# A change to a kernel

A Trainium2 kernel in raw Bass. Each change is traced through the code before it is run; then its result is given, and at the end why.

## The inputs

From the reference program:

~~~python
kernel_name = 'mk_conv_seq_d4_conv_nchw256_r2_3ae6a3'
~~~

The reference program's inputs, by name, type and shape:

~~~text
x: float32 [4, 128, 96, 96]
L0_conv_mag_w: float32 [128, 128]
L0_conv_mag_b: float32 [128]
L0_conv_phase_w: float32 [256, 256]
L0_conv_phase_b: float32 [256]
L0_conv_mag_gamma: float32 [128]
L0_conv_mag_beta: float32 [128]
L0_conv_mag_mean: float32 [128]
L0_conv_mag_var: float32 [128]
L0_conv_phase_gamma: float32 [256]
L0_conv_phase_beta: float32 [256]
L0_conv_phase_mean: float32 [256]
L0_conv_phase_var: float32 [256]
L0_conv_alpha: float32 [1]
L1_conv_cv1_w: float32 [64, 128]
L1_conv_cv1_b: float32 [64]
L1_conv_scale_w: float32 [1, 64, 1, 1]
L1_conv_in_proj_w: float32 [128, 64]
L1_conv_conv_w: float32 [64, 1, 3, 3]
L1_conv_conv_b: float32 [64]
L1_conv_x_proj_w: float32 [4, 10, 64]
L1_conv_dt_w: float32 [4, 64, 8]
L1_conv_dt_b: float32 [4, 64]
L1_conv_A_logs: float32 [256, 1]
L1_conv_Ds: float32 [256]
L1_conv_ln_g: float32 [64]
L1_conv_ln_b: float32 [64]
L1_conv_out_proj_w: float32 [64, 64]
L1_conv_cv2_w: float32 [128, 64]
L1_conv_cv2_b: float32 [128]
L2_conv_cpe1_w: float32 [128, 1, 3, 3]
L2_conv_cpe1_b: float32 [128]
L2_conv_n1_g: float32 [128]
L2_conv_n1_b: float32 [128]
L2_conv_inproj_w: float32 [128, 128]
L2_conv_inproj_b: float32 [128]
L2_conv_actproj_w: float32 [128, 128]
L2_conv_actproj_b: float32 [128]
L2_conv_dwc_w: float32 [128, 1, 3, 3]
L2_conv_dwc_b: float32 [128]
L2_conv_qk_w: float32 [128, 256]
L2_conv_qk_b: float32 [256]
L2_conv_lepe_w: float32 [128, 1, 3, 3]
L2_conv_lepe_b: float32 [128]
L2_conv_outproj_w: float32 [128, 128]
L2_conv_outproj_b: float32 [128]
L2_conv_cpe2_w: float32 [128, 1, 3, 3]
L2_conv_cpe2_b: float32 [128]
L2_conv_n2_g: float32 [128]
L2_conv_n2_b: float32 [128]
L2_conv_fc1_w: float32 [128, 512]
L2_conv_fc1_b: float32 [512]
L2_conv_fc2_w: float32 [512, 128]
L2_conv_fc2_b: float32 [128]
L3_conv_weight: float32 [128, 128, 3, 3]
~~~

## The kernel

This version passes the check below. Parts that the changes do not touch are left out, as marked.

~~~python
from contextlib import ExitStack
import numpy as np
import concourse.bass as bass
from concourse import mybir
F32 = mybir.dt.float32
BF16 = mybir.dt.bfloat16
ACT = mybir.ActivationFunctionType
ALU = mybir.AluOpType
ds = bass.ds
P = 128
CM = 64
ROWS = 8
HALF = ROWS // 2
BANK = 512
CREDIT = 3
QUERY = 6
AHEAD = 5
HEADS = 8
RANK = 8
EPS = 1e-5
TAPS = [(0, 0), (0, -1), (0, 1), (-1, 0), (1, 0), (-1, -1), (-1, 1), (1, -1), (1, 1)]
# ... lines 22 to 32 stand in the diff
    deepest = max(lag for lag, _ in stages)
    def step(t, parity, whole):
        for lag, stage in stages:
            if whole or 0 <= t - lag < count:
                stage(t - lag, (parity - lag) % 2)
    start = min(deepest + 1, count)
    pairs = 0 if unrolled else (count - 1 - start) // 2
    for t in range(start):
        step(t, t % 2, False)
    if pairs >= 2:
        with eng.Fori(0, pairs, 1) as k:
            for u in range(2):
                step(2 * k + (start + u), (start + u) % 2, True)
        start += 2 * pairs
    for t in range(start, count + deepest):
        step(t, t % 2, False)
def chained(eng, count, stages):
    deepest = max(lag for lag, _ in stages)
    def step(t):
        for lag, stage in stages:
            if 0 <= t - lag < 2 * count:
                stage((t - lag) // count, (t - lag) % count, (t - lag) % 2)
    for t in range(deepest + 2):
        step(t)
    for sweep, (start, stop) in enumerate(((deepest + 2, count), (count + deepest + 2, 2 * count))):
        pairs = (stop - start) // 2
        if pairs >= 2:
            with eng.Fori(0, pairs, 1) as k:
                for u in range(2):
                    for lag, stage in stages:
                        stage(sweep, 2 * k + (start + u - lag - sweep * count), (start + u - lag) % 2)
            start += 2 * pairs
        for t in range(start, stop + deepest + (2 if sweep == 0 else 0)):
            step(t)
def overlapped(eng, count, runs, static=()):
    def blocks(t):
        return [[t - start - lag for lag, _ in stages] for start, stages in runs]
    def active(t):
        found = []
        for n, bs in enumerate(blocks(t)):
            if any(0 <= b < count for b in bs):
                if n in static or not all(1 <= b <= count - 2 for b in bs):
                    return None
                found.append(n)
        return found
    stop = max(start + max(lag for lag, _ in stages) for start, stages in runs) + count
    t = 0
    while t < stop:
        inside, pairs = active(t), 0
        while inside and t + 2 * pairs + 1 < stop and active(t + 2 * pairs) == inside == active(t + 2 * pairs + 1):
            pairs += 1
        if pairs >= 2:
            with eng.Fori(0, pairs, 1) as k:
                for u in range(2):
                    for n in inside:
                        start, stages = runs[n]
                        for lag, stage in stages:
                            stage(2 * k + (t + u - start - lag), (t + u - start - lag) % 2)
            t += 2 * pairs
            continue
        for bs, (start, stages) in zip(blocks(t), runs):
            for b, (lag, stage) in zip(bs, stages):
                if 0 <= b < count:
                    stage(b, b % 2)
        t += 1
def build(nc, t, out):
    B, _, S, _ = t["x"].shape
    NB = S // ROWS
    N = S * S
    BLK = ROWS * S
    HC = HALF * S
# ... lines 104 to 117 left out
    with ctx:
# ... lines 119 to 145 left out
        def mat(name, cols=P, rows=P, dt=F32):
            names[name] = sb("m_" + name, [rows, cols], dt)
            return names[name]
        ident = mat("ident")
        cen128 = mat("cen128")
        avg128 = mat("avg128")
        avg64 = mat("avg64")
# ... lines 153 to 157 left out
        same_half = mat("same_half")
# ... lines 159 to 162 left out
        cen64 = mat("cen64", CM)
# ... lines 164 to 178 left out
        groups = {"fc1_b": 4, "taps": 36, "l1taps": 6, "l1_D": 4, "fc1_o": 4, "q_bs": 4, "q_b1": 2, "q_nb": 2}
        at, width = {}, 0
        for name in HOST_COLS + CHIP_COLS:
            at[name] = width
            width += groups[name] if name in groups else 1
        host_width = at[CHIP_COLS[0]]
        cols = sb("cols", [P, width])
        def col(name, n=0, rows=slice(0, P)):
            return cols[rows, at[name] + n:at[name] + n + 1]
# ... lines 188 to 199 left out
        def signal(name, owner):
            s = sem(name)
            block_signals.append((s, owner))
# ... lines 203 to 220 left out
        for d in "fr":
            c_sets.append({k: signal(f"c{d}_{k}", o) for k, o in (
# ... lines 223 to 269 left out
        f2_z = signal("f2_z", "a")
        f2_num = signal("f2_num", "p")
        f2_phiz = signal("f2_phiz", "v")
        f2_centre = signal("f2_centre", "a")
        f2_conv = signal("f2_conv", "p")
        f2_lepe = signal("f2_lepe", "v")
        f2_ta = signal("f2_ta", "g")
        f2_out = signal("f2_out", "p")
        f2_t2 = signal("f2_t2", "v")
        f2_tab = [sem(f"f2_tab{n}") for n in range(2)]
        v_stored = sem("v_stored")
        x_stored = [sem(f"x_stored{n}") for n in range(2)]
        x_shifted = [sem(f"x_shifted{n}") for n in range(2)]
        ti_stored = [sem(f"ti_stored{n}") for n in range(2)]
        ti_shifted = [sem(f"ti_shifted{n}") for n in range(2)]
        shift_begun = sem("shift_begun")
        rows_seen = sem("rows_seen")
        side_taps = sem("side_taps")
        v_shifted = [sem(f"v_shifted{n}") for n in range(2)]
        g_fc1 = signal("g_fc1", "p")
        g_gelu = signal("g_gelu", "a")
        g_fc2 = signal("g_fc2", "p")
        g_x3 = signal("g_x3", "v")
        g_tap7 = signal("g_tap7", "v")
        g_t = signal("g_t", "v")
        g_yc = signal("g_yc", "p")
        g_sq = signal("g_sq", "a")
        g_var = signal("g_var", "p")
        g_log = signal("g_log", "a")
        g_rstd = signal("g_rstd", "a")
        g_tn = signal("g_tn", "v")
        g_sign = signal("g_sign", "a")
        h_mm = signal("h_mm", "p")
        h_scale = signal("h_scale", "a")
        h_store = [sem(f"h_store{n}") for n in range(2)]
        borders = sem("borders")
        tap_done = [sem(f"tap_done{n}") for n in range(CHAIN)]
        l0_steps = sem("l0_steps")
        l0_join = sem("l0_join")
        setup_steps = sem("setup_steps")
        def credit(eng, owner):
            for s, o in block_signals:
                if o == owner:
                    eng.sem_inc(s, CREDIT * (4 if s is g_fc1 or s is g_gelu else 1))
            for n, s in enumerate(tap_done):
                if owner == ("a" if n == 0 else "v"):
                    eng.sem_inc(s, CREDIT)
        def all_done(eng, i, *signals):
            eng.wait_ge(ready, 1)
            for s in signals:
                k = 4 if s is g_fc1 or s is g_gelu else 1
                eng.wait_ge(s, i * (NB * k) + (NB + CREDIT) * k)
        G_ALL = (g_fc1, g_gelu, g_fc2, g_x3, g_sign)
        rhs_l1 = R[0][0:CM, 0:2 * CM]
        cv1 = R[0][0:CM, 256:384]
        opj2 = R[0][0:CM, 384:512]
        cv2T = R[0][0:CM, 512:640]
        cv2Ts = R[0][0:CM, 640:768]
        xp_r = R[1][0:RANK, 0:4 * P]
        dt_r = R[1][0:RANK, 512:512 + 4 * P]
        bc_r = R[1][0:2, 1024:1024 + 4 * P]
        half_ones = R[1][0:2, 1536:1664]
        ones_row = R[1][0:1, 1664:1792]
        kb_row = R[1][0:1, 1792:1920]
        w3_nat = R[2][:, 0:9 * P]
        w3_T = R[2][:, 9 * P:18 * P]
        reptaps = {c: R[3][:, 12 * n:12 * n + 12] for n, c in enumerate(shifted)}
        shift_mask = R[3][:, 64:96]
        raw_in = R[3][:, 128:256]
# ... lines 339 to 345 stand in the diff
            (rhs_l1, t["inprojT"]),
            (cv1, t["cv1_w"]), (opj2[:, 0:64], t["out_proj"]), (opj2[:, 64:128], t["out_proj"]), (cv2T, t["cv2T"]),
            (raw_in, t["inproj_w"]), (raw_act, t["actproj_w"]), (raw_fc1, t["fc1_w"]),
            (fc2[:, :].rearrange("p (j o) -> p j o", j=4), t["fc2_w"].rearrange("(j p) o -> p j o", p=P)),
            (w_q[:, :], t["qk_w"][:, 0:P]), (w_k[:, :], t["qk_w"][:, P:2 * P]),
            (w_out[:, :], t["outproj_w"]), (kb_row, t["kb_row"]), (half_ones, t["c_half"]),
            (w3_nat, t["w3_nat"]), (w3_T, t["w3_T"]),
            (cols[:, 0:host_width], t["cols"]),
        ]
        for j in range(2):
# ... lines 356 to 361 stand in the diff
                loads.append((reptaps[conv][32 * q:32 * q + 32, :].rearrange("c (j w) -> c j w", j=4),
                              t["cols"].rearrange("(j c) n -> c j n", j=4)[:, :, c0:c0 + 3]))
        below = slice(at["l1taps"] + 3, at["l1taps"] + 6)
        late_loads = [(cols[CM:P, below], t["cols"][0:CM, below])]
        for k in range(4):
            lo, hi = P * k + CM * (k % 2), P * k + CM * (k % 2) + CM
            late_loads.append((xp_r[:, lo:hi], t["x_proj"][k, 0:RANK, :]))
            late_loads.append((dt_r[:, lo:hi], t["dt_wT"][k]))
        for sweep in range(2):
            for half in range(2):
                for what in range(2):
                    c0 = P * (2 * sweep + what) + CM * half
                    late_loads.append((bc_r[half:half + 1, c0:c0 + CM],
                                       t["x_proj"][2 * sweep + half, RANK + what:RANK + what + 1, :]))
        def by_row(ap):
            return ap.rearrange("p (r w) -> p r w", w=S)
        def is_first(b):
            return isinstance(b, int) and b == 0
        def following(b):
            return b if isinstance(b, int) and b == NB - 1 else b + 1
        def kcs(p):
            return R[3][:, (2 + 2 * p) * BLK:(4 + 2 * p) * BLK].rearrange("p (n c) -> p n c", n=NT)
        def tok_table(p, which):
            v = region_tile(3, 6 + p).rearrange("p (s n j) -> p s n j", s=2, n=NT)[:, which]
            return v.unsqueeze(3).broadcast_to((P, NT, CM, 2))
        def by_pairs(ap):
            return ap.rearrange("p n (j e) -> p n j e", e=2)
        def by_tile(ap):
            return ap.rearrange("p (n c) -> p n c", n=NT)
        def signs():
            return R[0][:, :].bitcast(BF16)[:, SP * SP:2 * SP * SP].rearrange("p (h w) -> p h w", w=SP)
        def pad_rows(k, b, parts, up=0):
            return padded(k)[parts, ds(ROWS * b + (1 - up), ROWS), 1:1 + S].rearrange("p (a r) w -> p a r w", a=2)
        def token_psum(p):
            v = psum[:, 5 - 3 * p:8 - 3 * p, :].rearrange("p a c -> p (a c)")[:, 0:NT * 2 * P]
            return v.rearrange("p (n c) -> p n c", c=2 * P)
        def shifted_rows(p):
            return work[:, 6 * BLK + p * REP:6 * BLK + (p + 1) * REP]
        def quarter(n):
            return R[2][:, n * QUARTER:(n + 1) * QUARTER]
        x_tile = [region_tile(2, p) for p in range(2)]
        pair_sum = [R[2][:, (8 + 2 * p) * QUARTER:(10 + 2 * p) * QUARTER] for p in range(2)]
        quad_sum = [quarter(12 + p) for p in range(2)]
        low_pos = [quarter(14 + p) for p in range(2)]
        low_wide = [R[2][:, (16 + 2 * p) * QUARTER:(18 + 2 * p) * QUARTER] for p in range(2)]
        high = [R[2][:, 5 * BLK + p * 9 * S:5 * BLK + (p + 1) * 9 * S].rearrange("p (r w) -> p r w", w=S)
                for p in range(2)]
        hs_pos = [R[2][:, (30 + 4 * p) * QUARTER:(34 + 4 * p) * QUARTER] for p in range(2)]
        hs_neg = [R[2][:, (38 + 4 * p) * QUARTER:(42 + 4 * p) * QUARTER] for p in range(2)]
        low_neg = [quarter(46 + p) for p in range(2)]
        out_low = R[2][:, 48 * QUARTER:50 * QUARTER]
        def scanned(eng, i, sweep, key, b, back):
            if sweep == 1 and isinstance(b, int) and b < back:
                eng.wait_ge(c_sets[0][key], done(i, NB - back + b))
            else:
                eng.wait_ge(c_sets[sweep][key], done(i, b - back))
        def sweep_block(sweep, b):
            return b if sweep == 0 else b * (-1) + (NB - 1)
        block = ctx.enter_context(nc.Block())
        @block.sync
        def _(sp):
            for dst, src in loads:
                sp.dma_start(dst, src).then_inc(setup_loaded, 16)
            sp.wait_ge(setup_vec, 1)
            sp.wait_ge(setup_loaded, 16 * len(loads))
            for dst, src in late_loads:
                sp.dma_start(dst, src).then_inc(late_loaded, 16)
            for p in range(2):
                sp.sem_inc(h_store[p], 16)
# ... lines 431 to 580 left out
        def _(a):
            credit(a, "a")
            a.wait_ge(setup_loaded, 16 * len(loads))
            a.wait_ge(setup_vec, 2)
            a.activation(col("root"), col("mag_var"), ACT.Sqrt, bias=col("eps"))
            a.activation(col("root2"), col("ph_var"), ACT.Sqrt, bias=col("eps"))
            a.activation(w3[:, :], w3_T, ACT.Sign)
            a.activation(w3_nat, w3_nat, ACT.Abs, accum_out=col("w3_s"))
            a.activation(col("l1_A0"), col("l1_A0"), ACT.Exp)
            a.activation(col("l1_A1"), col("l1_A1"), ACT.Exp).then_inc(setup_act, 1)
# ... lines 591 to 602 left out
            def silu_z(i):
                def stage(b, p):
# ... lines 605 to 607 left out
                    for half, up in ((slice(0, CM), 0), (slice(CM, P), 1)):
                        a.activation(pad_rows(3, b, half, up=up), rows_of(pair(3))[0:CM], ACT.Identity,
# ... lines 610 to 615 left out
            def scale_out(i, bank):
                def stage(b, p):
                    a.wait_ge(h_mm, done(i, b))
                    a.wait_ge(h_store[p], landed(i, b, p))
                    a.activation(halves(tile(p)), pair(bank(p)), ACT.Copy, scale=col("w3_s")).then_inc(h_scale, 1)
                return stage
            def conv_run(i):
                def silu_u(b, p):
                    a.wait_ge(b_mm, done(i, b))
                    a.activation(halves(flat(2, b)[0:CM]), pair(2 * p)[0:CM], ACT.Silu, bias=col("l1_cb", rows=slice(0, CM)))
                    turned = R[2][CM:P, 0:N].rearrange("p (w h) -> p h w", h=S)[:, ds(ROWS * b, ROWS), :]
                    a.activation(turned.rearrange("p (a r) w -> p a r w", a=2), rows_of(pair(2 * p))[CM:P], ACT.Silu,
                                 bias=col("l1_cb", rows=slice(CM, P))).then_inc(b_act, 1)
                return [(3, silu_u)]
            def middle(i, following_runs):
                def soft(sweep, b, p):
# ... lines 632 to 640 left out
                    a.activation(tile(p), tile(p), ACT.Ln, bias=col("one")).then_inc(c["log"], 1)
# ... lines 642 to 659 left out
                def root(b, p):
                    a.wait_ge(d_var, done(i, b))
                    a.activation(tile(p)[:, 0:HC], psum[:, 4, 0:HC], ACT.Ln, bias=col("eps")).then_inc(d_log, 1)
# ... lines 663 to 666 left out
                norm_run = [(0, turned), (2, root), (1, squares)]
# ... lines 668 to 678 left out
                def root(b, p):
                    a.wait_ge(e1["var"], done(i, b))
                    a.activation(halves(tile(2 + p)), pair(6), ACT.Ln, bias=col("eps")).then_inc(e1["log"], 1)
# ... lines 682 to 690 left out
                cpe1_run = [(0, cpe1_centre), (3, root), (2, squares)]
                def silu_act(b, p):
                    a.wait_ge(e2_mm, done(i, b))
                    a.activation(halves(flat(2, b)), pair(4), ACT.Silu, bias=col("act_o")).then_inc(e2_act, 1)
# ... lines 695 to 723 left out
                def query_exp(b, p):
                    a.wait_ge(f2_q, done(i, b))
                    a.wait_ge(f2_phi, done(i, b - 2))
                    for j in range(2):
                        last = a.activation(region_tile(3, 8 + p)[:, HC * j:HC * (j + 1)], psum[:, QUERY + j, 0:HC], ACT.Relu,
                                            scale=-1.0, bias=col("q_nb", j))
# ... lines 730 to 735 left out
                def reciprocal(b, p):
                    a.wait_ge(f2_den, done(i, b))
                    a.activation(pair(2), pair(2), ACT.Ln, bias=col("tiny")).then_inc(f2_log, 1)
# ... lines 739 to 752 left out
                def g_root(b, p):
                    a.preload_act_table_set("natural_log_exp_and_others")
                    a.wait_ge(g_var, done(i, b))
                    a.activation(halves(tile(2 + p)), pair(6), ACT.Ln, bias=col("eps")).then_inc(g_log, 1)
# ... lines 757 to 778 left out
        def _(pe):
            credit(pe, "p")
            pe.wait_ge(setup_vec, 3)
            pe.wait_ge(setup_loaded, 16 * len(loads))
# ... lines 783 to 791 left out
            pe.matmul(psum[:, 3, 0:1], rhs_l1, col("l1_cv1b", rows=slice(0, CM)), start=True, stop=True)
# ... lines 793 to 798 left out
            def product(bank, terms):
                for s in range(2):
                    for n, (weights, moving) in enumerate(terms):
# ... lines 802 to 810 left out
            def shifted_taps(conv, bank, p, fresh):
                rows = shifted_rows(p).rearrange("p (j r w) -> p j r w", j=4, w=SP)
                for dw in range(3):
                    for j in range(4):
                        for s in range(2):
                            c0, half = P * dw + 32 * j, slice(CM * s, CM * s + CM)
                            last = pe.matmul(psum[32 * j:32 * j + 32, bank + s, 0:HC], shifted[conv][half, c0:c0 + 32],
                                             rows[half, j, :, dw:dw + S], start=(fresh and dw == 0), stop=(dw == 2))
# ... lines 819 to 834 left out
            def l3(i, bank, lag):
                def stage(b, p):
# ... lines 837 to 841 left out
                    for s in range(2):
                        for n, (dh, dw) in enumerate(TAPS):
# ... lines 844 to 849 left out
            def conv_run(i):
                def l1_conv(b, p):
# ... lines 852 to 855 left out
                    for n in range(3):
                        for s in range(2):
                            half = slice(CM * s, CM * s + CM)
                            rows = padded(3)[half, ds(ROWS * b + (2 + (HALF - 1) * s), HALF), n:n + S]
                            pe.matmul(psum[:, 2 * p + s, 0:HC], lower[n][half, :], rows, start=(n == 0), stop=False)
                    pe.wait_ge(b_taps[2], done(i, b))
                    for s in range(2):
                        last = pe.matmul(psum[:, 2 * p + s, 0:HC], same_half[:, :], static(tile(6 + p))(s), start=False,
# ... lines 864 to 866 left out
            def middle(i, following_runs):
# ... lines 868 to 881 left out
                def yc(b, p):
# ... lines 883 to 885 left out
                    for s in range(2):
                        last = pe.matmul(psum[CM * s:CM * s + CM, 2 * p, 0:HC], cen64[:, :], static(tile(4 + p))(s),
                                         start=True, stop=True)
                    last.then_inc(d_yc, 1)
                def var(b, p):
                    pe.wait_ge(d_sq, done(i, b))
                    pe.wait_ge(d_log, done(i, b - 1))
                    pe.matmul(psum[:, 4, 0:HC], avg64[:, :], tile(p)[:, 0:HC], start=True, stop=True).then_inc(d_var, 1)
                def l1_out(b, p):
# ... lines 895 to 897 left out
                    for s in range(2):
                        half = slice(CM * s, CM * s + CM)
                        last = pe.matmul(psum[:, 6 + s, 0:HC], w_l1out[half, :], flat(1, b)[half, 0:HC], start=True, stop=True)
# ... lines 901 to 909 left out
                def centre(b, p):
                    pe.wait_ge(e1["t"], done(i, b))
                    pe.wait_ge(e1["tn"], done(i, b - 2))
                    product(2 + 2 * p, [(cen128, image_rows(1, b))]).then_inc(e1["yc"], 1)
                def var(b, p):
# ... lines 915 to 920 left out
                    product(6, [(avg128, static(tile(2 + p)))]).then_inc(e1["var"], 1)
# ... lines 922 to 942 left out
                def keys(b, p):
# ... lines 944 to 951 left out
                    for n in range(NT):
                        tokens = region_tile(3, p)[:, P * n:P * (n + 1)]
                        pe.matmul(kin[:, n, 0:P], tokens, w_k[:, :], start=True, stop=True)
                        last = pe.transpose(kin[:, n, P:2 * P], tokens, ident[:, :])
# ... lines 956 to 963 left out
                def kv_sum(b, p):
# ... lines 965 to 982 left out
                    for n in range(NT):
# ... lines 984 to 986 left out
                        last = pe.matmul(psum[32 * j:32 * j + 32, 1, 0:P], avg128[:, 0:32],
# ... lines 988 to 994 left out
                pe.matmul(psum[:, 5, 0:P], acc[:, 0:P], ident[:, :], start=True, stop=True)
                pe.matmul(psum[:, 5, P:2 * P], acc[:, P:2 * P], ident[:, :], start=True, stop=True)
                pe.matmul(psum[:, 4, 300:301], acc[:, 2 * P:3 * P], col("part"), start=True, stop=True)\
                    .then_inc(kv_pe, 1)
                pe.wait_ge(kv_vec, i * 4 + 2)
                pe.matmul(psum[:, 0, 0:P], ident[:, :], turned[:, 0:P], start=True, stop=False)
# ... lines 1001 to 1013 left out
                def attend(b, p):
                    pe.wait_ge(f2_qc, done(i, b))
                    pe.wait_ge(f2_qs, done(i, b))
                    pe.wait_ge(f2_lepe, done(i, b - 1))
                    pe.sem_inc(shift_begun, 1)
                    for which, weights in enumerate((kv, kv_rot)):
                        for j in range(2):
                            for s in range(2):
                                half = slice(CM * s, CM * s + CM)
                                last = pe.matmul(psum[CM * j:CM * j + CM, 4 + s, 0:HC], weights[half, CM * j:CM * j + CM],
                                                 static(region_tile(3, 4 + 2 * which + p)[half])(j), start=(which == 0),
                                                 stop=False)
                    last.then_inc(f2_num, 1)
                def convolve(b, p):
                    pe.wait_ge(v_shifted[p], i * (32 * NB) + (b * 32 + (64 - 32 * p)))
                    pe.sem_inc(shift_begun, 1)
                    shifted_taps("lepe", 4, p, False).then_inc(f2_conv, 1)
                def project(b, p):
                    pe.wait_ge(f2_ta, done(i, b))
                    pe.wait_ge(f2_t2, done(i, b - 1))
                    product(0, [(w_out, static(tile(2 + p)))]).then_inc(f2_out, 1)
                pipelined(pe, NB, [(2, attend), (2, convolve), (3, project), (0, next_query), (0, denominator)], unrolled=True)
                def g_centre(b, p):
                    pe.wait_ge(g_t, done(i, b))
                    pe.wait_ge(g_tn, done(i, b - 1))
                    product(2, [(cen128, flat_rows(3, b))]).then_inc(g_yc, 1)
                def g_variance(b, p):
                    pe.wait_ge(g_sq, done(i, b))
                    pe.wait_ge(g_log, done(i, b - 1))
                    product(6, [(avg128, static(tile(2 + p)))]).then_inc(g_var, 1)
                def up(j):
                    def stage(b, p):
                        if j == 0:
                            if is_first(b):
                                pe.wait_ge(f2_t2, done(i, NB - 1))
                            pe.wait_ge(g_tn, done(i, b))
                        pe.wait_ge(g_gelu, steps(i, b, 4, 4 * CREDIT + j))
                        product(0, [(fc1[:, P * j:P * (j + 1)], flat_rows(2, b))]).then_inc(g_fc1, 1)
                    return stage
                def down(j):
                    def stage(b, p):
                        if j == 0:
                            pe.wait_ge(g_x3, done(i, b - 1))
                        pe.wait_ge(g_gelu, steps(i, b, 4, 4 * CREDIT + j + 1))
                        for s in range(2):
                            last = pe.matmul(psum[:, 4 + s, 0:HC], fc2[:, P * j:P * (j + 1)], static(tile(4 + j))(s),
                                             start=(j == 0), stop=(j == 3))
                        if j == 3:
                            last.then_inc(g_fc2, 1)
                    return stage
                mlp = [(3, up(0)), (4, down(3)), (3, up(1)), (2, g_centre), (3, up(2)), (2, g_variance),
                       (3, down(0)), (3, up(3)), (3, down(1)), (3, down(2))]
                overlapped(pe, NB, [(0, mlp)] + following_runs, static=(2,))
            overlapped(pe, NB, [(0, [(3, xz(0)), (0, l0(0))]), (NB, conv_run(0))], static=(1,))
            with pe.Fori(0, B - 1, 1) as i:
                middle(i, [(15, [(3, xz(i + 1)), (0, l0(i + 1)), (0, l3(i, lambda p: 5, 1))]), (15 + NB, conv_run(i + 1))])
            middle(B - 1, [])
            pipelined(pe, NB, [(0, l3(B - 1, lambda p: 5 * p, 2))])
        @block.vector
        def _(v):
            credit(v, "v")
            count = [0]
            def link(ins):
                count[0] += 1
                ins.then_inc(setup_steps, 1)
                v.wait_ge(setup_steps, count[0])
            v.memset(xp_r, 0.0)
            v.memset(dt_r, 0.0)
            link(v.memset(bc_r, 0.0))
            v.memset(ones_row, 1.0).then_inc(setup_vec, 1)
            v.wait_ge(setup_loaded, 16 * len(loads))
# ... lines 1085 to 1090 stand in the diff
            link(v.tensor_scalar(cv2Ts, cv2T, col("l1_scale", rows=slice(0, CM)), None, ALU.mult))
            v.memset(col("spare"), 0.0).then_inc(setup_vec, 1)
            v.wait_ge(setup_act, 1)
            for name, root_name in (("mag", "root"), ("ph", "root2")):
                link(v.reciprocal(col(root_name), col(root_name)))
                link(v.tensor_tensor(col(name + "_s"), col(name + "_gamma"), col(root_name), ALU.mult))
                link(v.tensor_tensor(col(name + "_o"), col(name + "_b"), col(name + "_mean"), ALU.subtract))
                link(v.tensor_tensor(col(name + "_o"), col(name + "_o"), col(name + "_s"), ALU.mult))
                link(v.tensor_tensor(col(name + "_o"), col(name + "_o"), col(name + "_beta"), ALU.add))
                link(v.tensor_scalar(col(name + "_ns"), col(name + "_s"), -1.0, None, ALU.mult))
                link(v.tensor_scalar(col(name + "_no"), col(name + "_o"), -1.0, None, ALU.mult))
            v.tensor_scalar(col("nalpha"), col("alpha"), -1.0, None, ALU.mult)
            for n in range(2):
                v.tensor_scalar(col(f"l1_A{n}"), col(f"l1_A{n}"), -1.0, None, ALU.mult)
            v.tensor_scalar(col("w3_s"), col("w3_s"), 1.0 / (9 * P), None, ALU.mult)
            for j in range(2):
                v.tensor_scalar(col("q_b1", j), col("q_bs", 2 * j), 1.0, None, ALU.add)
                v.tensor_scalar(col("q_nb", j), col("q_bs", 2 * j), -1.0, None, ALU.mult)
                v.memset(kmean[j][:, :], 0.0)
            for conv in ("cpe1", "cpe2"):
                v.tensor_scalar(tap_weight(conv, (0, 0)), tap_weight(conv, (0, 0)), 1.0, None, ALU.add)
            link(v.reduce_sum(col("Dsum"), cols[:, at["l1_D"]:at["l1_D"] + 4], mybir.AxisListType.X))
            link(v.tensor_tensor(shift_mask[:, :], ident[:, 0:32], ident[:, 32:64], ALU.add))
            link(v.tensor_tensor(shift_mask[:, :], shift_mask[:, :], ident[:, 64:96], ALU.add))
            link(v.tensor_tensor(shift_mask[:, :], shift_mask[:, :], ident[:, 96:128], ALU.add))
            for conv in shifted:
                for dw in range(3):
                    for j in range(4):
                        c0 = P * dw + 32 * j
                        v.tensor_scalar(shifted[conv][:, c0:c0 + 32], shift_mask[:, :], reptaps[conv][:, 3 * j + dw:3 * j + dw + 1],
                                        None, ALU.mult)
            v.tensor_scalar(w_in[:, :], raw_in, col("n1_g"), None, ALU.mult)
            v.tensor_scalar(w_act[:, :], raw_act, col("n1_g"), None, ALU.mult)
            v.tensor_scalar(fc1[:, :], raw_fc1, col("n2_g"), None, ALU.mult)
            v.wait_ge(setup_pe, 1)
            v.wait_ge(late_loaded, 16 * len(late_loads))
            for n in range(3):
                v.tensor_scalar(lower[n][:, :], same_half[:, :], col("l1taps", 3 + n), None, ALU.mult)
            v.tensor_copy(w_xz[:, :], psum[:, 0, 0:128])
            v.tensor_copy(w_l1out[:, :], psum[:, 0, 256:384])
            v.tensor_copy(kbias[:, :], psum[:, 0, 384:512])
            for n in range(2):
                v.tensor_copy(w_dt[n][:, :], psum[:, 1, P * n:P * (n + 1)])
                v.tensor_copy(w_B[n][:, :], psum[:, 2, 2 * P * n:2 * P * n + P])
                v.tensor_copy(w_C[n][:, :], psum[:, 2, 2 * P * n + P:2 * P * (n + 1)])
            v.tensor_copy(col("xz_b"), psum[:, 3, 0:1])
            v.tensor_tensor(col("in_o"), psum[:, 3, 2:3], col("in_b"), ALU.add)
            v.tensor_tensor(col("act_o"), psum[:, 3, 3:4], col("act_b"), ALU.add)
            v.tensor_tensor(cols[:, at["fc1_o"]:at["fc1_o"] + 4], psum[:, 3, 4:8], cols[:, at["fc1_b"]:at["fc1_b"] + 4], ALU.add)
            link(v.memset(R[0][:, :], 0.0))
            v.sem_inc(ready, 1)
            def begin(i, over):
                def split(b, p):
                    xr = x_tile[p].rearrange("p (r w) -> p r w", w=S)
                    pairs = pair_sum[p].rearrange("p (r w) -> p r w", w=S // 2)
                    quads = quad_sum[p].rearrange("p (r w) -> p r w", w=S // 2)
                    wide = low_wide[p].rearrange("p (r w e) -> p r w e", w=S // 2, e=2)
                    wrows = low_wide[p].rearrange("p (r w) -> p r w", w=S)
                    v.wait_ge(x_in[p], landed(i, b, p))
                    v.tensor_tensor(pairs, xr[:, :, 0::2], xr[:, :, 1::2], ALU.add).then_inc(l0_steps, 1)
                    v.wait_ge(l0_steps, steps(i, b, 3, 1))
                    v.tensor_tensor(quads, pairs[:, 0::2, :], pairs[:, 1::2, :], ALU.add).then_inc(l0_steps, 1)
                    v.wait_ge(l0_steps, steps(i, b, 3, 2))
                    v.wait_ge(l0_mm, done(i, b - 2))
                    v.tensor_scalar(wide, quads.unsqueeze(3).broadcast_to((P, HALF, S // 2, 2)), 0.25, None, ALU.mult)\
                        .then_inc(l0_steps, 1)
                    v.wait_ge(l0_steps, steps(i, b, 3, 3))
                    v.tensor_tensor(high[p][:, 1:1 + ROWS, :].rearrange("p (r e) w -> p r e w", e=2),
                                    xr.rearrange("p (r e) w -> p r e w", e=2),
# ... lines 1160 to 1198 left out
            def middle(i, following_runs):
# ... lines 1200 to 1209 left out
                def scan(sweep, b, p):
# ... lines 1211 to 1214 left out
                    start = col("zero") if is_first(b) else tile(7 - p)[:, edge:edge + 1]
# ... lines 1216 to 1225 left out
                def rows(b, p):
# ... lines 1227 to 1229 left out
                    v.scalar_tensor_tensor(out=tile(4 + p)[0:CM], in0=flat(2, b)[0:CM], scalar=col("Dsum", rows=slice(0, CM)),
                                           in1=flat(3, b)[0:CM], op0=ALU.mult, op1=ALU.add).then_inc(d_rows, 1)
                def normalise(b, p):
                    v.wait_ge(d_rstd, done(i, b))
                    v.wait_ge(d_gate, done(i, b - 2))
                    v.scalar_tensor_tensor(out=tile(2 + p)[:, 0:HC], in0=tile(p)[:, 0:HC], scalar=col("l1_g"),
                                           in1=psum[:, 2 * p, 0:HC], op0=ALU.mult, op1=ALU.mult).then_inc(d_norm, 1)
                def gate(b, p):
                    v.wait_ge(d_norm, done(i, b))
                    v.scalar_tensor_tensor(out=flat(1, b)[:, 0:HC], in0=tile(2 + p)[:, 0:HC], scalar=col("l1_b"),
                                           in1=flat(1, b)[:, 0:HC], op0=ALU.add, op1=ALU.mult).then_inc(d_gate, 1)
                def residual(b, p):
                    v.wait_ge(d_mm, done(i, b))
                    x = prow(0, b).rearrange("p (a r) w -> p a r w", a=2)
                    v.scalar_tensor_tensor(out=x, in0=rows_of(pair(6)), scalar=col("cv2_b"), in1=x, op0=ALU.add, op1=ALU.add)\
# ... lines 1245 to 1268 left out
                def ti(b, p):
                    v.wait_ge(e2_in, done(i, b))
                    v.tensor_scalar(prow(3, b).rearrange("p (a r) w -> p a r w", a=2), rows_of(pair(6)), col("in_o"),
# ... lines 1272 to 1290 left out
                def key_turned(b, p):
# ... lines 1292 to 1294 left out
                    for which, given in enumerate((f1_kc, f1_ks)):
# ... lines 1296 to 1299 left out
                def query_phi(b, p):
                    v.wait_ge(f2_exp, done(i, b))
                    v.wait_ge(f2_qs, done(i, b - 2))
                    for j in range(2):
                        half = slice(HC * j, HC * (j + 1))
                        last = v.scalar_tensor_tensor(out=tile(p)[:, half], in0=psum[:, QUERY + j, 0:HC], scalar=col("q_b1", j),
                                                      in1=region_tile(3, 8 + p)[:, half], op0=ALU.add, op1=ALU.max)
# ... lines 1307 to 1320 left out
                for j in range(2):
                    own = slice(CM * j, CM * j + CM)
                    for s in range(2):
                        half = slice(CM * s, CM * s + CM)
                        last = v.tensor_scalar(kmean[j][half, half], headmask[own, own], psum[own, 4, 300:301], float(P) / N,
# ... lines 1326 to 1330 left out
                    for s in range(2):
                        last = v.scalar_tensor_tensor(out=kv[CM * s:CM * s + CM, own], in0=psum[own, 0, own], scalar=1.0 / N,
                                                      in1=headmask[own, own], op0=ALU.mult, op1=ALU.mult)
                last.then_inc(kv_vec, 1)
                v.wait_ge(kv_pe, i * 3 + 3)
                v.tensor_copy(kv_rot[:, :], psum[:, 1, 0:P]).then_inc(kv_vec, 1)
                def bank_tap(n):
                    def stage(b, p):
                        if n == 1:
                            v.wait_ge(f2_conv, done(i, b))
                        else:
                            v.wait_ge(side_taps, sided(i, "lepe", b, 1))
                        v.scalar_tensor_tensor(out=rows_of(pair(4)),
                                               in0=prow(0, b, *TAPS[n]).rearrange("p (a r) w -> p a r w", a=2),
                                               scalar=tap_weight("lepe", TAPS[n]), in1=rows_of(pair(4)),
                                               op0=ALU.mult, op1=ALU.add).then_inc(side_taps, 1)
                    return stage
                def add_taps(b, p):
                    v.wait_ge(side_taps, sided(i, "lepe", b, 2))
                    v.wait_ge(f2_centre, done(i, b))
                    v.wait_ge(f2_out, done(i, b - 2))
                    v.tensor_tensor(halves(tile(2 + p)), halves(tile(4 + p)), pair(4), ALU.add).then_inc(f2_lepe, 1)
                def weigh(b, p):
                    v.wait_ge(f2_z, done(i, b))
                    v.tensor_tensor(halves(tile(p)), halves(tile(p)), pair(2), ALU.mult).then_inc(f2_phiz, 1)
                def residual2(b, p):
                    v.wait_ge(f2_out, done(i, b))
                    for s in range(2):
                        x = prow(1, b, rows=HALF, skip=HALF * s)
                        last = v.scalar_tensor_tensor(out=x, in0=pair(0)[:, s].rearrange("p (r w) -> p r w", w=S),
                                                      scalar=col("out_b"), in1=x, op0=ALU.add, op1=ALU.add)
                    last.then_inc(f2_t2, 1)
                pipelined(v, NB, [(0, next_query_phi), (0, weigh), (1, bank_tap(1)), (1, bank_tap(2)), (1, add_taps),
                                  (2, residual2)])
                def tap_7(b, p):
                    acc = by_row(chain_tile(p))
                    v.wait_ge(tap_done[-1], tapped(i, b))
                    v.scalar_tensor_tensor(out=acc, in0=prow(1, b, *TAPS[7]), scalar=tap_weight("cpe2", TAPS[7]), in1=acc,
                                           op0=ALU.mult, op1=ALU.add).then_inc(g_tap7, 1)
                def tap_8(b, p):
                    v.wait_ge(g_tap7, done(i, b))
                    v.scalar_tensor_tensor(out=by_row(flat(3, b)), in0=prow(1, b, *TAPS[8]),
                                           scalar=tap_weight("cpe2", TAPS[8]), in1=by_row(chain_tile(p)),
                                           op0=ALU.mult, op1=ALU.add).then_inc(g_t, 1)
                def g_normalise(b, p):
                    v.wait_ge(g_rstd, done(i, b))
                    v.tensor_tensor(halves(flat(2, b)), halves(tile(2 + p)), pair(2), ALU.mult).then_inc(g_tn, 1)
                def x3(b, p):
                    v.wait_ge(g_fc2, done(i, b))
                    v.scalar_tensor_tensor(out=halves(flat(3, b)), in0=pair(4), scalar=col("fc2_b"),
                                           in1=halves(flat(3, b)), op0=ALU.add, op1=ALU.add).then_inc(g_x3, 1)
                taps = [(1, chain_tap(v, i, "cpe2", tap, 1, chain_tile)) for tap in VECTOR_TAPS]
                mlp = [(4, x3)] + taps + [(2, g_normalise), (1, tap_7), (1, tap_8)]
                overlapped(v, NB, [(0, mlp)] + following_runs)
            overlapped(v, NB, [(0, begin(0, False)), (NB, conv_run(0))])
            with v.Fori(0, B - 1, 1) as i:
                middle(i, [(15, begin(i + 1, True)), (15 + NB, conv_run(i + 1))])
            middle(B - 1, [])
def constants(S):
    f = np.float32
    c, d = np.arange(P)[:, None], np.arange(P)[None, :]
    eye = (c == d).astype(f)
    same_half = (c % CM == d % CM).astype(f)
    cen64 = same_half - f(1 / CM)
    rot = np.zeros((P, P), f)
    rot[0::2, 1::2][np.arange(P // 2), np.arange(P // 2)] = -1
    rot[1::2, 0::2][np.arange(P // 2), np.arange(P // 2)] = 1
    half = np.zeros((2, P), f)
# ... lines 1399 to 1405 stand in the diff
    ang = np.concatenate([np.broadcast_to(at[:, None, :], (S, S, k)), np.broadcast_to(at[None, :, :], (S, S, k))], -1)
    nb, blk = S // ROWS, ROWS * S
    ang = ang.reshape(nb, blk, 2 * k)
    cs = np.stack([np.cos(ang), np.sin(ang)]).astype(f)
    tok = cs.reshape(2, nb, blk // P, P, 2 * k).transpose(1, 3, 0, 2, 4).reshape(nb, P, blk)
    ch = np.repeat(cs, 2, axis=3).transpose(1, 3, 0, 2).reshape(nb, P, 2 * blk)
    out["tab_tok"], out["tab_ch"] = np.ascontiguousarray(tok), np.ascontiguousarray(ch)
    return out
def layout(x):
    g = {k: np.asarray(v) for k, v in x.items()}
    l0 = {k[8:]: v for k, v in g.items() if k.startswith("L0_conv_")}
    l1 = {k[8:]: v for k, v in g.items() if k.startswith("L1_conv_")}
    l2 = {k[8:]: v for k, v in g.items() if k.startswith("L2_conv_")}
    w3 = g["L3_conv_weight"]
    a = constants(g["x"].shape[-1])
    a["x"] = g["x"]
    a["ph_aT"], a["ph_bT"] = l0["phase_w"][:P, :P].T, l0["phase_w"][:P, P:].T
    a["magT"] = l0["mag_w"].T
    a["inprojT"], a["cv1_w"], a["out_proj"] = l1["in_proj_w"].T, l1["cv1_w"], l1["out_proj_w"]
    a["cv2T"], a["x_proj"], a["dt_wT"] = l1["cv2_w"].T, l1["x_proj_w"], l1["dt_w"].transpose(0, 2, 1)
    for name in ("inproj_w", "actproj_w", "fc1_w", "fc2_w", "qk_w", "outproj_w"):
        a[name] = l2[name]
    a["kb_row"] = l2["qk_b"][None, P:]
    a["w3_nat"] = w3.reshape(P, 9 * P)
    a["w3_T"] = w3.transpose(1, 2, 3, 0).reshape(P, 9 * P)
    def twice(v):
        return np.concatenate([v, v])
    A, Ds, cw = l1["A_logs"].reshape(4, CM), l1["Ds"].reshape(4, CM), l1["conv_w"].reshape(CM, 9)
    columns = {
        "mag_b": l0["mag_b"], "mag_gamma": l0["mag_gamma"], "mag_beta": l0["mag_beta"], "mag_mean": l0["mag_mean"],
# ... lines 1436 to 1442 stand in the diff
        "out_b": l2["outproj_b"], "cpe2_b": l2["cpe2_b"], "n2_g": l2["n2_g"], "n2_b": l2["n2_b"], "fc2_b": l2["fc2_b"],
        "fc1_b": l2["fc1_b"].reshape(4, P).T,
        "taps": np.concatenate([l2[c + "_w"].reshape(P, 9) for c in ("cpe1", "dwc", "lepe", "cpe2")], axis=1),
        "l1taps": np.concatenate([np.concatenate([cw[:, 0:3], cw[:, 3:6]]),
                                  np.concatenate([cw[:, 6:9], np.zeros((CM, 3), cw.dtype)])], axis=1),
        "l1_D": twice(Ds.T),
    }
    a["cols"] = np.concatenate([columns[n].reshape(P, -1) for n in HOST_COLS], axis=1)
    return {k: np.ascontiguousarray(v) for k, v in a.items()}
def kernel(**inputs):
    import concourse.bacc as bacc
    from concourse.bass_utils import run_bass_kernel_spmd
    arrays = layout(inputs)
    nc = bacc.Bacc("TRN2", target_bir_lowering=False, num_devices=1)
    aps = {k: nc.dram_tensor("in_" + k, v.shape, mybir.dt.from_np(v.dtype), kind="ExternalInput").ap()
           for k, v in arrays.items()}
    out = nc.dram_tensor("out", arrays["x"].shape, F32, kind="ExternalOutput").ap()
    build(nc, aps, out)
    got = run_bass_kernel_spmd(nc, [{"in_" + k: v for k, v in arrays.items()}], core_ids=[0])
    return got.results[0]["out"]
~~~

## The check

Each version is built for the chip and then run in the instruction-level simulator with its race detector on. The run must end, and the outputs must be finite and agree with the reference within bounds. A version can fail by a data race, a semaphore race, a deadlock, NaN or inf, wrong values, a read of memory that it has not written, or a refusal by the build. The simulator fills memory that was never written with NaN and refuses most reads of bytes that still belong to an earlier tile.

## Change 1, to the kernel above

~~~diff
--- before.py
+++ after.py
@@ -22,11 +22,11 @@
 VECTOR_TAPS = (1, 2, 3, 4, 5, 6)
 CHAIN = 1 + len(VECTOR_TAPS)
 HOST_COLS = ["mag_b", "mag_gamma", "mag_beta", "mag_mean", "mag_var", "ph_b", "ph_gamma", "ph_beta", "ph_mean", "ph_var",
-             "alpha", "l1_dtb0", "l1_dtb1", "l1_A0", "l1_A1", "l1_g", "l1_b", "l1_scale", "l1_cb", "l1_cv1b", "cv2_b",
+             "alpha", "l1_dtb0", "l1_dtb1", "l1_A0", "l1_A1", "l1_gb", "l1_scale", "l1_cb", "l1_cv1b", "cv2_b",
              "cpe1_b", "n1_g", "n1_b", "in_b", "act_b", "dwc_b", "q_b", "lepe_b", "out_b", "cpe2_b", "n2_g", "n2_b",
              "fc2_b", "fc1_b", "taps", "l1taps", "l1_D"]
 CHIP_COLS = ["fc1_o", "mag_s", "mag_o", "mag_ns", "mag_no", "ph_s", "ph_o", "ph_ns", "ph_no", "nalpha", "xz_b",
-             "in_o", "act_o", "q_bs", "q_b1", "q_nb", "w3_s", "spare", "zero", "one", "part", "eps", "tiny", "Dsum", "root", "root2"]
+             "in_o", "act_o", "q_bs", "q_b1", "q_nb", "w3_s", "spare", "l1_g", "zero", "l1_b", "one", "part", "eps", "tiny", "Dsum", "root", "root2"]
 def tap_column(tap):
     return 3 * (tap[0] + 1) + tap[1] + 1
 def pipelined(eng, count, stages, unrolled=False):
@@ -339,7 +339,7 @@
         raw_act = R[3][:, 256:384]
         raw_fc1 = R[3][:, 384:896]
         loads = [
-            (ident[:, :], t["c_ident"]), (cen128[:, :], t["c_cen128"]), (avg128[:, :], t["c_avg128"]), (avg64[:, :], t["c_avg64"]),
+            (ident[:, :], t["c_ident"]), (cen128[:, :], t["c_cen128"]), (avg128[:, :], t["c_avg128"]),
             (headmask[:, :], t["c_headmask"]), (rot[:, :], t["c_rot"]), (rotT[:, :], t["c_rotT"]),
             (cen64[:, :], t["c_cen64"][:, 0:CM]), (same_half[:, :], t["c_e2"]),
             (ph_a[:, :], t["ph_aT"]), (ph_b[:, :], t["ph_bT"]), (magT[:, :], t["magT"]),
@@ -356,6 +356,10 @@
             for s in range(2):
                 loads.append((cols[CM * s:CM * s + CM, at["q_bs"] + 2 * j:at["q_bs"] + 2 * j + 2],
                               t["cols"][CM * j:CM * j + CM, at["q_b"]:at["q_b"] + 2]))
+        for s in range(2):
+            for n, name in enumerate(("l1_g", "l1_b")):
+                loads.append((cols[CM * s:CM * s + CM, at[name]:at[name] + 2],
+                              t["cols"][CM * n:CM * n + CM, at["l1_gb"]:at["l1_gb"] + 2]))
         for conv in shifted:
             for q in range(4):
                 c0 = at["taps"] + 9 * convs.index(conv) + 6 * (q % 2)
@@ -1085,6 +1089,9 @@
             v.memset(col("zero"), 0.0)
             v.memset(col("one"), 1.0)
             v.memset(col("part"), 1.0 / 32)
+            v.memset(avg64[:, :], 0.0)
+            for s in range(2):
+                v.memset(avg64[CM * s:CM * s + CM, CM * s:CM * s + CM], 1.0 / CM)
             v.memset(col("tiny"), 1e-6)
             link(v.memset(col("eps"), EPS))
             v.memset(col("spare"), 0.0).then_inc(setup_vec, 1)
@@ -1399,7 +1406,7 @@
     half[0, :CM], half[1, CM:] = 1, 1
     out = {"c_ident": eye, "c_cen128": eye - f(1 / P), "c_avg128": np.full((P, P), 1 / P, f),
            "c_headmask": (c // (P // HEADS) == d // (P // HEADS)).astype(f), "c_rot": rot, "c_rotT": rot.T.copy(),
-           "c_cen64": cen64, "c_avg64": (c // CM == d // CM).astype(f) * f(1 / CM), "c_e2": same_half, "c_half": half}
+           "c_cen64": cen64, "c_e2": same_half, "c_half": half}
     k = P // 4
     theta = f(1) / (f(10000.0) ** (np.arange(k, dtype=f) / f(k))).astype(f)
     at = (np.arange(S, dtype=f)[:, None] * theta).astype(f)
@@ -1436,7 +1443,7 @@
         "mag_var": l0["mag_var"], "ph_b": l0["phase_b"][:P], "ph_gamma": l0["phase_gamma"][:P],
         "ph_beta": l0["phase_beta"][:P], "ph_mean": l0["phase_mean"][:P], "ph_var": l0["phase_var"][:P],
         "alpha": np.repeat(l0["alpha"], P), "l1_dtb0": l1["dt_b"][:2].ravel(), "l1_dtb1": l1["dt_b"][2:].ravel(),
-        "l1_A0": A[:2].ravel(), "l1_A1": A[2:].ravel(), "l1_g": twice(l1["ln_g"]), "l1_b": twice(l1["ln_b"]),
+        "l1_A0": A[:2].ravel(), "l1_A1": A[2:].ravel(), "l1_gb": np.concatenate([l1["ln_g"], l1["ln_b"]]),
         "l1_scale": twice(l1["scale_w"].ravel()), "l1_cb": twice(l1["conv_b"]), "l1_cv1b": twice(l1["cv1_b"]),
         "cv2_b": l1["cv2_b"], "cpe1_b": l2["cpe1_b"], "n1_g": l2["n1_g"], "n1_b": l2["n1_b"], "in_b": l2["inproj_b"],
         "act_b": l2["actproj_b"], "dwc_b": l2["dwc_b"], "q_b": l2["qk_b"][:P], "lepe_b": l2["lepe_b"],
~~~

### Trace

1. The diff, in its order.
 - `HOST_COLS`: `l1_g`, `l1_b` become one column, `l1_gb`.
 - `CHIP_COLS`: gains `l1_g` before `zero` and `l1_b` before `one`.
 - `loads`: drops the DMA into `avg64`.
 - `loads`: gains four DMAs of [64, 2] into `cols`, at `l1_g` and `l1_b`.
 - Vector setup: one memset of `avg64` to 0 and two memsets of its diagonal 64x64 blocks to 1/64.
 - `constants`: drops `c_avg64`.
 - `layout`: `l1_gb` is `ln_g` followed by `ln_b`.

2. Column offsets. `at` is built from the name lists, and `host_width = at[CHIP_COLS[0]]` is still the offset of `fc1_o`. The host part is one column narrower and the chip part two wider, so `cols` grows by one column, 4 bytes per partition. `a["cols"]` is concatenated over the same `HOST_COLS`. `l1_gb` has 64 + 64 = 128 values, since `twice` made 128 from each before, so `reshape(P, -1)` gives one column. The destination `cols[:, 0:host_width]` and its source agree in width.

3. Which values reach `l1_g` and `l1_b`? For s=0, n=0 the destination is rows 0:64 at `l1_g`, and the source rows are 0:64 of `l1_gb`, which hold `ln_g`. For s=1, n=0 the destination is rows 64:128 with the same source. For n=1 the source rows are 64:128, holding `ln_b`, and the destinations are rows 0:64 and 64:128 at `l1_b`. Both columns equal the former `twice(...)` values. Every row of both is written.

4. Each load is two columns wide. The second source column is `l1_scale`, the next name in `HOST_COLS`, so the read stays inside `t["cols"]`. The second destination column is `zero` after `l1_g` and `one` after `l1_b`. Those two constants receive scale weights. Does that survive? The Vector block runs `v.wait_ge(setup_loaded, 16 * len(loads))` and only then `v.memset(col("zero"), 0.0)` and `v.memset(col("one"), 1.0)`. The memsets overwrite the whole columns after every load has landed.

5. Is that wait sound as a count? `setup_loaded` takes 16 from each load, and the wait asks for the sum over all of them. The Trainium skill, in its DMA page, says that intermediate values of a semaphore shared by DMAs prove nothing about one DMA, but here the wait is for the full total, which only all completions can reach. The list is complete before the block bodies run, and SP, ACT, PE and Vector all take `len(loads)` from it. The change is minus one plus four, so three more loads. A stale literal is not used anywhere printed.

6. Could another engine see `zero` or `one` between the load and the memset? ACT waits `setup_vec` at 2. The values come as follows: 1 from `ones_row`; 2 from the `spare` memset in the hunk, which follows `link(v.memset(col("eps"), EPS))`; 3 from the `spare` memset after the `cv2Ts` link. ACT's reads of the constants therefore come after both memsets. PE waits for 3. The scan's `col("zero")` read is on the Vector queue, long after several links. The block that holds GpSimd's setup is left out, so nothing is claimed on it beyond that its stage work is gated by `ready`, where `all_done` shows it.

7. Do the loads overlap each other? The `q_bs` loads cover `q_bs` columns 0:2 and 2:4, and `q_bs` has a group of 4. The new ones cover `l1_g`, `zero`, `l1_b`, `one`; `spare` lies before and `part` after. Halves are disjoint in rows. The large `cols` load stops before `fc1_o`. `late_loads` into `cols` touch only `l1taps`. No byte is written by two DMAs.

8. `avg64` contents. The old constant was 1/64 where `c // CM == d // CM`, else 0. The new memsets give 0 on [0:128, 0:128], then 1/64 at [0:64, 0:64] and at [64:128, 64:128]. The result is identical, and 1/64 is exact in fp32. Start partitions 0 and 64 sit on quadrant starts, and a memset into SBUF is legal on Vector. The dropped load was the printed user of `c_avg64`.

9. Who reads `avg64`? `var` in the PE's `middle`: `pe.matmul(psum[:, 4, 0:HC], avg64[:, :], ...)`. PE passed `pe.wait_ge(setup_vec, 3)`. The three memsets precede the linked `eps` memset on the same queue, and increments 2 and 3 follow it. The data is written before the first read, and the waits that guarded the old load are not needed for it.

10. Are the three overlapping memsets ordered? None carries `link`. The first writes all of `avg64`, the next rewrites rows 0:64. This is write after write, with no read in between. The Trainium skill describes Vector's queue as strict FIFO, and its warning that the DRAIN gives no safety names a read after a write; it does not state a failure for two writes. Both writes stream through one 8-stage pipe in order. The setup also depends on in-order completion: `xp_r` and `dt_r` are memset without increments, and SP's late DMAs over them rely on the later `bc_r` and `ones_row` memsets. A detector that accepts that treats an earlier Vector write as done no later than a following one. The second diagonal block starts in quadrant 2, so the skill's model holds it until earlier work finishes. The pair at rows 0:64 is what remains, with FIFO write order as its cover.

11. Reads of `l1_g` and `l1_b` are in `normalise` and `gate`, both on Vector after `ready`. The Vector queue passed the full load wait long before. These are [P, 1] fp32 scalars as before.

12. Weighing. Values match, counts match, and the clobbered constants are rewritten behind the full wait. The riskiest new access is the unlinked rewrite of `avg64[0:64, 0:64]` after the full memset, closed by Vector's FIFO order and by the `eps` link before any reader. A strict same-engine write-write check would give a data race; that is the residual risk. The forecast is a pass.

Verdict before the run: it passes the check (chance of passing: 74 in 100).

### Result

The version failed with a data race.

~~~text
RaceCondition: Single-core race (core 0)
WRITE(m_avg64) without proper synchronization with prior op WRITE(m_avg64) which is DVE instruction #8, but this WRITE is only synchronized with DVE instructions through #3.
Prior Instruction I-11947 : DVE Memset out=[dt.float32@m_avg64_set:[[128, 128], [1, 128]]] mode=Const constant=0 
Current Instruction I-11948 : DVE Memset out=[dt.float32@m_avg64_set:[[128, 64], [1, 64]]] mode=Const constant=1015021568 
~~~

## Trying a fix

The message names two writes of `m_avg64`. Counted from `v.memset(xp_r, 0.0)` as Vector instruction 1, the linked `bc_r` memset is 3, `ones_row` 4, `zero` 5, `one` 6, `part` 7 and the added `v.memset(avg64[:, :], 0.0)` 8. The current write, 64 columns of constant 1015021568 (the bits of 1/64), is the first diagonal block, rows 0:64. The last Vector wait before it is the `bc_r` link, hence "through #3". The `eps` link comes too late. Step 10's queue order is not accepted as cover. Each diagonal block needs a wait on the full memset. Wrapping that memset in `link` serves both; the blocks are disjoint and need none between them. `zero` and `one` are rewritten behind the full `setup_loaded` wait.

~~~diff
--- before.py
+++ after.py
@@ -1090,5 +1090,5 @@
             v.memset(col("one"), 1.0)
             v.memset(col("part"), 1.0 / 32)
-            v.memset(avg64[:, :], 0.0)
+            link(v.memset(avg64[:, :], 0.0))
             for s in range(2):
                 v.memset(avg64[CM * s:CM * s + CM, CM * s:CM * s + CM], 1.0 / CM)
~~~

The wait now covers instruction 8 before either diagonal block is written, and the `eps` link covers both blocks before increments 2 and 3 of `setup_vec`. `link` keeps its own count, so the extra `setup_steps` increment shifts later waits consistently. No space is added. What remains is a reader in a left-out block that sees `zero` or `one` early, or an ill-placed column; the printed waits speak against both. Chance of passing: 93 in 100.

The patched version passed the check.

The run confirms that the linked full memset clears the race; no chip run was made. The patch cures it and keeps the whole change. "The last Vector wait before it is the `bc_r` link" is false: `v.wait_ge(setup_loaded, 16 * len(loads))` is later, but counts only DMAs. The forecast's "printed waits" neither place columns nor cover GpSimd's left-out setup.

## Why change 1 failed

The rule behind the message: when two Vector writes overlap, the second needs a wait or an explicit drain that covers the first; a wait may be on the first write's own increment or on that of a later Vector compute instruction. Before the change `avg64` had one printed writer, its DMA in `loads`, and its reader PE waited for `setup_loaded`, so no such pair existed.

Whether a chip would be harmed is not settled (not run). The Trainium skill's Vector engine page reports stale data for an unwaited read after a write, which is not this pair.

The trace in hindsight. Step 10 found the exact pair, noted "None carries `link`", and then closed it wrongly with "Vector's queue as strict FIFO". Issue order was taken as proof of completion.

Its supporting argument also fails. The fact that a waiter on a later increment may count earlier Vector writes as done says nothing about a next Vector instruction that performs no wait. In the printed code `xp_r` and `dt_r` are different regions, and SP waits before its DMAs touch them, so they are no precedent for an overlapping rewrite.

The printed helper shows what was needed: `ins.then_inc(setup_steps, 1)` followed by `v.wait_ge(setup_steps, count[0])`. The patched version puts it on the full memset.

The step's held-instruction point fits the skill's model for the s=1 block, which starts at partition 64. It does not fit s=0, which starts in the same quadrant as the full memset.

Step 12 named a strict write-write check as the residual risk, yet forecast a pass. One sentence of step 7, "No byte is written by two DMAs", is false as worded: the first entry of `late_loads` rewrites three `l1taps` columns on rows 64:128 that the large `cols` load has already written. SP issues it only after `sp.wait_ge(setup_loaded, 16 * len(loads))`, so those two writes are ordered and have no part in this failure.

To carry over. When a change to raw Bass code fills a tile and then rewrites part of it on the same Vector queue, check for a completion wait between the two overlapping writes. Queue order does not satisfy the race detector, even when no read stands between them.
